# Frequency-masked attention with residual plus capacity-limited top-1 expert layer

A Trainium2 kernel in Tile, and a series of changes to it. Each change is traced through the code, then its result is given.

The kernel normalizes each batch's tokens into `xnT`, filters the query and key weights through the sigmoid frequency mask, and projects queries, keys and values for four heads at a time. The main loop runs 512 windows, eight for each block of 512 queries; each window scores two key blocks on TensorE, applies `Exp` on ScalarE, and multiplies with the values, while row maxima for later blocks run ahead on shared PSUM banks. Odd probability tiles are added to even ones by accumulating DMAs, even tiles are summed on GpSimd, and `close_steps` normalizes a finished block, projects it and adds it to `out`. The `agenda` lists place loads, projections, routing, closing steps and the expert's gather, add and scatter in chosen windows. Compute engines are pinned to program order by `InOrder` once `on` is rebound to it, and dependencies through tiles, slots and DRAM tensors such as `out` order the rest.

## The inputs

The reference program's inputs, by name, type and shape:

~~~text
L0_attn_x: float32 [4, 2048, 512]
L0_attn_w_qkv: float32 [512, 1536]
L0_attn_w_out: float32 [512, 512]
L0_attn_b_out: float32 [512]
L0_attn_mask_logits: float32 [17]
L0_ffn_w_gate: float32 [512, 8]
L0_ffn_w_expert: float32 [512, 512]
L0_ffn_b_expert: float32 [512]
~~~

## The kernel

This version passes the check below.

~~~python
import itertools
import math
from contextlib import ExitStack
from types import SimpleNamespace
import numpy as np
import concourse.bass as bass
import concourse.tile as tile
from concourse import mybir
from concourse._compat import with_exitstack
F32 = mybir.dt.float32
BF16 = mybir.dt.bfloat16
I32 = mybir.dt.int32
AF = mybir.ActivationFunctionType
ALU = mybir.AluOpType
AX = mybir.AxisListType
PSUM = bass.MemoryType.PSUM
DRAM = bass.MemoryType.DRAM
B, S, DM = 4, 2048, 512
H, DH = 16, 32
NF = DH // 2 + 1
E, CAP = 8, 100
P = 128
NT = S // P
NR = DM // P
HG = P // DH
NG = H // HG
QB = 512
NQ = S // QB
TQ = QB // P
SLOTS = E * CAP
ST = -(-SLOTS // P)
NTAB = 4
FAR = 1 << 20
EPS = 1e-5
SCALE = 1.0 / math.sqrt(DH)
WIN = 2
NW = NT // WIN
MAX_AHEAD = 40
def shape_constants():
    d = np.arange(DH)
    angle = 2.0 * np.pi * np.outer(np.arange(NF), d) / DH
    waves = np.concatenate([np.cos(angle), np.sin(angle)])
    waves[[NF, 2 * NF - 1]] = 0.0
    weight = np.full(NF, 2.0 / DH)
    weight[[0, NF - 1]] = 1.0 / DH
    weighted = waves * np.concatenate([weight, weight])[:, None]
    freq = np.stack([np.tile(weighted, (1, P // DH)), np.tile(waves, (1, P // DH))], axis=1)
    i = np.arange(P)
    eye = np.eye(P)
    upto = i[:, None] <= i[None, :]
    same_head = i[:, None] // DH == i[None, :] // DH
    square = np.stack([eye, upto, same_head], axis=1)
    falling = np.broadcast_to(E - np.arange(E), (P, E))
    token = np.arange(NT)[None, :] * P + i[:, None]
    return {
        "c_freq": freq.astype(np.float32),
        "c_square": square.astype(np.float32),
        "c_falling": np.ascontiguousarray(falling, dtype=np.float32),
        "c_token": token.astype(np.float32),
    }
class InOrder:
    def __init__(self, tc, engine):
        self.tc, self.engine = tc, engine
    def __getattr__(self, name):
        act = getattr(self.engine, name)
        def pinned(*args, **kwargs):
            before = len(self.tc.nc.cur_bb.bb.instructions)
            done = act(*args, **kwargs)
            if "dma_start" in name:
                every = self.tc.nc.cur_bb.bb.instructions
                mine = [i for i in every[before:] if i.engine == done.ins.engine and i is not done.ins]
                last = next(i for i in reversed(every[:before]) if i.engine == done.ins.engine)
                for ins in mine:
                    self.tc.add_manual_dep(
                        ins,
                        last.name,
                        mybir.DependencyInfo(mybir.DependencyClass.NoSync, mybir.DependencyReason.DATA),
                        reason="in order",
                    )
                    last = ins
            return self.tc.keep_in_program_order(done)
        return pinned
@with_exitstack
def attention_and_top1_experts(ctx: ExitStack, tc: tile.TileContext, a: dict, out: bass.AP):
    nc = tc.nc
    x = a["L0_attn_x"].rearrange("b (g t p) d -> b g p t d", t=TQ, p=P)
    o = out.rearrange("b (g t p) d -> b g p t d", t=TQ, p=P)
    w_qkv = a["L0_attn_w_qkv"].rearrange("(r p) n -> p r n", p=P)
    const = ctx.enter_context(tc.tile_pool(name="const", bufs=1))
    rows = a["L0_attn_x"].rearrange("b s d -> (b s) d")
    out_rows = out.rearrange("b s d -> (b s) d")
    dram1 = ctx.enter_context(tc.tile_pool(name="dram1", bufs=1, space=DRAM))
    scratch = ctx.enter_context(tc.tile_pool(name="scratch", bufs=2, space=DRAM))
    psum = ctx.enter_context(tc.tile_pool(name="psum", bufs=1, space=PSUM))
    array = psum.tile([P, 8, QB], F32, name="array")
    turns = itertools.cycle(range(8))
    def bank():
        return array[:, next(turns), :]
    def joined(i, j):
        if j == i + 1:
            return [(slice(0, 2), array[:, i : i + 2, :])]
        return [(slice(0, 1), array[:, i : i + 1, :]), (slice(1, 2), array[:, j : j + 1, :])]
    freq = const.tile([2 * NF, 2, P], F32, name="freq")
    nc.scalar.dma_start(out=freq, in_=a["c_freq"])
    square = const.tile([P, 3, P], F32, name="square")
    nc.scalar.dma_start(out=square, in_=a["c_square"])
    ident, upto, same_head = (square[:, j, :] for j in range(3))
    falling = const.tile([P, E], F32, name="falling")
    nc.scalar.dma_start(out=falling, in_=a["c_falling"])
    token = const.tile([P, NT], F32, name="token")
    nc.scalar.dma_start(out=token, in_=a["c_token"])
    mask = const.tile([2 * NF, 1], F32, name="mask")
    logit_col = a["L0_attn_mask_logits"].rearrange("(f o) -> f o", o=1)
    nc.scalar.dma_start(out=mask[0:NF], in_=logit_col)
    nc.scalar.dma_start(out=mask[NF : 2 * NF], in_=logit_col)
    ones = const.tile([P, P], F32, name="ones")
    nc.gpsimd.memset(ones, 1.0)
    ones_b = const.tile([P, P], BF16, name="ones_b")
    nc.gpsimd.memset(ones_b, 1.0)
    eps = const.tile([P, 1], F32, name="eps")
    nc.gpsimd.memset(eps, EPS)
    carry = const.tile([P, E], F32, name="carry")
    nc.gpsimd.memset(carry, 0.0)
    seq = ctx.enter_context(tc.tile_pool(name="seq", bufs=1))
    qkv = ctx.enter_context(tc.tile_pool(name="qkv", bufs=2))
    weights = ctx.enter_context(tc.tile_pool(name="weights", bufs=2))
    chunks = ctx.enter_context(tc.tile_pool(name="chunks", bufs=2))
    probs_pool = ctx.enter_context(tc.tile_pool(name="probs", bufs=3))
    work = ctx.enter_context(tc.tile_pool(name="work", bufs=2))
    small = ctx.enter_context(tc.tile_pool(name="small", bufs=1))
    def chunk(name):
        tag, bufs = ("y", 1) if name == "y" else ("xs", None)
        return chunks.tile([P, TQ, DM], F32, tag=tag, name=name, bufs=bufs)
    def probs(odd):
        name = "odd" if odd else "even"
        return probs_pool.tile([P, 2, 2, QB], F32, tag=name, name=name, bufs=3 if odd else 5)
    wd = [dram1.tile([P, NR, 3, P], F32, name=f"wd{c}") for c in range(NG)]
    raw = {}
    for s in range(2):
        for g in range(NR // 2):
            if g == 0:
                both = probs(s == 1)
            raw[s, g] = both[:, g]
            nc.scalar.dma_start(out=raw[s, g], in_=w_qkv[:, 2 * g : 2 * g + 2, s * DM : (s + 1) * DM])
    for c in range(NG):
        cols = slice(2 * DM + c * P, 2 * DM + (c + 1) * P)
        nc.scalar.dma_start(out=wd[c][:, :, 2, :], in_=w_qkv[:, :, cols])
    nc.scalar.activation(mask, mask, AF.Sigmoid)
    masked = work.tile([P, DM], F32, tag="num", name="masked")[0 : 2 * NF, 0:P]
    nc.vector.tensor_scalar(masked, freq[:, 0, :], mask[:, 0:1], None, ALU.mult)
    pf = bank()[:, 0:P]
    nc.tensor.matmul(pf, lhsT=masked, rhs=freq[:, 1, :], start=True, stop=True)
    filt = work.tile([P, DM], F32, tag="den", name="filt", bufs=1)[:, 0:P]
    nc.vector.tensor_tensor(filt, pf, same_head, ALU.mult)
    on = SimpleNamespace(tensor=nc.tensor, vector=nc.vector, scalar=nc.scalar, gpsimd=nc.gpsimd)
    def filter_weights(c):
        for s in range(2):
            pt, pw = bank(), bank()
            for r in range(NR):
                on.tensor.transpose(
                    pt[:, r * P : (r + 1) * P], raw[s, r // 2][:, r % 2, c * P : (c + 1) * P], ident
                )
            if s == 0:
                both = probs(c == 1)
            wt = both[:, s]
            on.scalar.copy(wt[:, 0, :], pt)
            for r in range(NR):
                at = slice(r * P, (r + 1) * P)
                on.tensor.matmul(pw[:, at], lhsT=wt[:, 0, at], rhs=filt, start=True, stop=True)
            on.scalar.copy(wt[:, 1, :], pw)
            nc.sync.dma_start(out=wd[c][:, :, s, :], in_=wt[:, 1, :].rearrange("p (r n) -> p r n", r=NR))
    xnT = seq.tile([P, NR, S], F32, name="xnT")
    def token_stage(b):
        stats = small.tile([P, NT, 6], F32, name="stats")
        mv = small.tile([P, NT, 2], F32, name="mv")
        rstd = small.tile([P, NT], F32, name="rstd")
        shift = small.tile([P, NT], F32, name="shift")
        held = {}
        def load(n, name="xs"):
            held[n] = chunk(name)
            nc.sync.dma_start(out=held[n], in_=x[b, n])
        def measure(i):
            on.vector.bn_stats(stats[:, i, :], held[i // TQ][:, i % TQ, :])
            on.vector.bn_aggr(mv[:, i, :], stats[:, i, :])
        def bias(i):
            row = held[i // TQ][:, i % TQ, :]
            on.gpsimd.tensor_tensor(row, row, b_out, ALU.add)
        def first_sums(n):
            nc.sync.dma_start(out=o[b, n], in_=held[n])
        def scale(first=0, last=NT):
            at = slice(first, last)
            on.scalar.activation(rstd[:, at], mv[:, at, 1], AF.Sqrt, bias=eps[:, 0:1])
            on.vector.reciprocal(rstd[:, at], rstd[:, at])
            on.gpsimd.tensor_tensor(shift[:, at], mv[:, at, 0], rstd[:, at], ALU.mult)
            on.gpsimd.tensor_scalar(shift[:, at], shift[:, at], -1.0, None, ALU.mult)
        def normalize(i):
            xn = held[i // TQ][:, i % TQ, :]
            on.scalar.activation(xn, xn, AF.Identity, bias=shift[:, i : i + 1], scale=rstd[:, i : i + 1])
        def turn(i):
            for j in (i, i + 1):
                px = bank()
                xn = held[j // TQ][:, j % TQ, :]
                for r in range(NR):
                    on.tensor.transpose(px[:, r * P : (r + 1) * P], xn[:, r * P : (r + 1) * P], ident)
                on.scalar.copy(xnT[:, :, j * P : (j + 1) * P], px.rearrange("p (r n) -> p r n", r=NR))
        logits = small.tile([P, NT, E], F32, name="logits")
        def score():
            pg = bank()
            for r in range(NR):
                for n in range(NQ):
                    on.tensor.matmul(
                        pg[DH * n : DH * (n + 1), :],
                        lhsT=w_gate[:, r, :],
                        rhs=xnT[:, r, n * QB : (n + 1) * QB],
                        start=(r == 0),
                        stop=(r == NR - 1),
                    )
            held["byx"] = work.tile([P, QB], F32, tag="byx", name="byx", bufs=1)
            on.scalar.copy(held["byx"], pg)
        def by_token():
            pg = bank()
            for t in range(TQ):
                at = slice(t * P, (t + 1) * P)
                on.tensor.transpose(pg[:, at], held["byx"][:, at], ident)
            on.vector.tensor_copy(
                logits.rearrange("p (n t) e -> p n t e", t=TQ),
                pg.rearrange("p (t n e) -> p n t e", t=TQ, n=NQ)[:, :, :, 0:E],
            )
        full = [P, NT, E]
        probs = small.tile(full, F32, name="probs")
        gate = small.tile([P, NT], F32, name="gate")
        first = small.tile([P, NT], F32, name="first")
        top = small.tile([P, NT], F32, name="top")
        total = small.tile([P, NT], F32, name="total")
        slot = small.tile([P, NT], I32, name="slot")
        entry = small.tile([P, NT, 2], F32, name="entry")
        chosen = small.tile(full, F32, name="chosen")
        placed = small.tile(full, F32, name="placed")
        count = small.tile([P, NT], F32, name="count")
        over = small.tile([P, NT], F32, name="over")
        def wide(row):
            return row.unsqueeze(2).to_broadcast(full)
        def in_array(of):
            copy = bank()[:, 0 : NT * E].rearrange("p (i e) -> p i e", e=E)
            on.scalar.copy(copy, of)
            return copy
        def below_top():
            on.vector.reduce_max(top, logits, axis=AX.X)
            on.gpsimd.tensor_tensor(probs, logits, wide(top), ALU.subtract)
            on.scalar.activation(probs, probs, AF.Exp)
        def divide():
            on.vector.reduce_sum(total, probs, axis=AX.X)
            on.vector.reciprocal(total, total)
            on.gpsimd.tensor_tensor(probs, probs, wide(total), ALU.mult)
        def best():
            on.vector.reduce_max(gate, probs, axis=AX.X)
            on.vector.tensor_tensor(chosen, in_array(probs), wide(gate), ALU.is_equal)
        def ranked():
            on.gpsimd.tensor_tensor(chosen, chosen, falling.unsqueeze(1).to_broadcast(full), ALU.mult)
        def first_best():
            on.vector.reduce_max(first, chosen, axis=AX.X)
            on.vector.tensor_tensor(chosen, in_array(chosen), wide(first), ALU.is_equal)
        def place():
            pp = bank()[:, 0 : NT * E]
            on.tensor.matmul(pp, lhsT=upto, rhs=chosen.rearrange("p i e -> p (i e)"), start=True, stop=False)
            before = carry.unsqueeze(1).to_broadcast(full)
            on.tensor.matmul(pp.rearrange("p (i e) -> p i e", e=E), lhsT=ones, rhs=before, start=False, stop=False)
            for i in range(NT - 1):
                later = NT - 1 - i
                on.tensor.matmul(
                    pp[:, (i + 1) * E :].rearrange("p (i e) -> p i e", e=E),
                    lhsT=ones,
                    rhs=chosen[:, i : i + 1, :].to_broadcast([P, later, E]),
                    start=False,
                    stop=(later == 1),
                )
            on.vector.tensor_tensor(placed, pp.rearrange("p (i e) -> p i e", e=E), chosen, ALU.mult)
        def carry_on():
            here = small.tile([P, E], F32, name="here")
            on.vector.reduce_sum(here, chosen.rearrange("p i e -> p e i"), axis=AX.X)
            on.gpsimd.tensor_tensor(carry, carry, here, ALU.add)
        def locate():
            on.vector.reduce_sum(count, placed, axis=AX.X)
            on.gpsimd.tensor_scalar(over, count, float(CAP), float(FAR), ALU.is_gt, ALU.mult)
            on.gpsimd.tensor_tensor(count, count, over, ALU.add)
        def note():
            on.gpsimd.tensor_scalar(over, first, -float(CAP), float(SLOTS - 1), ALU.mult, ALU.add)
            on.gpsimd.tensor_tensor(count, count, over, ALU.add)
            on.gpsimd.tensor_copy(slot, count)
            on.gpsimd.tensor_scalar(entry[:, :, 0], token, float(b * S), None, ALU.add)
            on.gpsimd.tensor_copy(entry[:, :, 1], gate)
        def enter(i):
            on.gpsimd.indirect_dma_start(
                tables[i % NTAB],
                bass.IndirectOffsetOnAxis(ap=slot[:, i : i + 1], axis=0),
                entry[:, i, :],
                None,
                bounds_check=SLOTS - 1,
                oob_is_err=False,
            )
        route = [score, by_token, below_top, divide, best, ranked, first_best, place, carry_on, locate, note]
        route += [lambda i=i: enter(i) for i in range(NT)]
        return load, measure, scale, normalize, turn, route, bias, first_sums
    qs, ks, vs = {}, {}, {}
    wg, wo = {}, {}
    def load_qkv_weights(k):
        wg[k] = weights.tile([P, NR, 3, P], F32, name="wg", bufs=1)
        nc.sync.dma_start(out=wg[k], in_=wd[k % NG])
    def load_out_weights(k):
        c = k % NG
        wo[k] = weights.tile([P, DM], F32, name="wo")
        nc.sync.dma_start(out=wo[k], in_=a["L0_attn_w_out"][c * P : (c + 1) * P, :])
    def columns(out, lhsT, rhs, **flags):
        for h in range(HG):
            at = slice(DH * h, DH * (h + 1))
            on.tensor.matmul(out[at], lhsT=lhsT[:, at], rhs=rhs, **flags)
    def query_key(k, n, s):
        cols = slice(n * QB, (n + 1) * QB)
        pq = bank()
        for r in range(NR):
            columns(pq, wg[k][:, r, s, :], xnT[:, r, cols], start=(r == 0), stop=(r == NR - 1))
        if s == 0:
            qs[k, n] = qkv.tile([P, QB], F32, tag="q", name="q", bufs=5)
            on.scalar.copy(qs[k, n], pq)
        else:
            if n == 0:
                ks[k] = qkv.tile([P, S], F32, tag="k", name="k")
            on.scalar.copy(ks[k][:, cols], pq)
    def value(k, n):
        if n == 0:
            vs[k] = qkv.tile([P, NT, P], F32, tag="v", name="v")
        pv = bank()
        for t in range(TQ):
            i = n * TQ + t
            tok = slice(t * P, (t + 1) * P)
            for r in range(NR):
                columns(
                    pv[:, tok],
                    xnT[:, r, i * P : (i + 1) * P],
                    wg[k][:, r, 2, :],
                    start=(r == 0),
                    stop=(r == NR - 1),
                )
        on.scalar.copy(vs[k][:, n * TQ : (n + 1) * TQ, :], pv.rearrange("p (t d) -> p t d", t=TQ))
    def projections(k):
        order = [(query_key, 0, 1), (query_key, 0, 0)]
        order += [(query_key, n, 1) for n in range(1, NQ)] + [(query_key, 1, 0)]
        order += [(value, n) for n in range(NQ)] + [(query_key, n, 0) for n in range(2, NQ)]
        return [lambda f=f, at=at: f(k, *at) for f, *at in order]
    stream = [
        (k, n, m, t, u)
        for k in range(B * NG)
        for n in range(NQ)
        for m in range(NQ)
        for t in range(TQ)
        for u in (1, 0)
    ]
    parts, negms = {}, {}
    full_blocks = []
    def max_matmuls(item, half):
        k, n, m, t, u = item
        for h in range(2):
            at = DH * (2 * u + h)
            on.tensor.matmul(
                array[:, half[h], :],
                lhsT=qs[k, n][at : at + DH, t * P : (t + 1) * P],
                rhs=ks[k][at : at + DH, m * QB : (m + 1) * QB],
                start=True,
                stop=True,
            )
    def max_reduce(item, half):
        k, n, m, t, u = item
        if (k, n) not in parts:
            parts[k, n] = small.tile([P, HG, TQ, NQ], F32, name="part", bufs=2)
        for heads, scored in joined(*half):
            part = parts[k, n][:, 2 * u : 2 * u + 2, t, m]
            on.vector.reduce_max(part[:, heads], scored, axis=AX.X)
        if (m, t, u) == (NQ - 1, TQ - 1, 0):
            full_blocks.append((k, n))
    negs = {}
    def max_negate(k, n):
        negs[k, n] = small.tile([P, HG * TQ], F32, name="neg")
        part = parts.pop((k, n)).rearrange("p h t m -> p (h t) m")
        on.vector.tensor_reduce(negs[k, n], part, AX.X, ALU.max, negate=True)
    def max_close(k, n):
        pn = bank()[0 : HG * TQ, 0:P]
        on.tensor.matmul(pn, lhsT=negs.pop((k, n)), rhs=ident, start=True, stop=True)
        rest = small.tile([HG * TQ, P], F32, name="rest")
        row = small.tile([HG * TQ, 3, P], BF16, name="row", bufs=2)
        on.scalar.copy(rest, pn)
        on.gpsimd.tensor_copy(row[:, 0, :], rest)
        for i in (1, 2):
            on.gpsimd.tensor_tensor(rest, rest, row[:, i - 1, :], ALU.subtract)
            on.gpsimd.tensor_copy(row[:, i, :], rest)
        negms[k, n] = qkv.tile([P, QB], BF16, tag="negm", name="negm", bufs=3)
        for i in range(3):
            nc.sync.dma_start(out=negms[k, n][i::DH, :], in_=row[:, i, :])
    taken = {}
    def expert_steps():
        def begin():
            w_exp = chunk("w_exp")
            nc.sync.dma_start(out=w_exp, in_=a["L0_ffn_w_expert"].rearrange("(r p) n -> p r n", p=P))
            b_exp = work.tile([P, DM], F32, tag="b_exp", name="b_exp", bufs=1)
            nc.sync.dma_start(out=b_exp, in_=a["L0_ffn_b_expert"].partition_broadcast(P))
            entries = small.tile([P, NTAB, ST, 2], F32, name="entries")
            for i, table in enumerate(tables):
                nc.sync.dma_start(out=entries[:, i], in_=table.rearrange("(t p) c -> p t c", p=P))
            entry = small.tile([P, ST, 2], F32, name="entry1")
            for i, op in enumerate((ALU.min, ALU.max)):
                on.vector.tensor_reduce(
                    entry[:, :, i], entries[:, :, :, i].rearrange("p n t -> p t n"), AX.X, op
                )
            who = small.tile([P, ST], I32, name="who")
            on.vector.tensor_copy(who, entry[:, :, 0])
            xg = [chunk("xg"), small.tile([P, ST - TQ, DM], F32, name="xg1")]
            for half in xg:
                on.gpsimd.memset(half, 0.0)
            mv = small.tile([P, ST, 2], F32, name="mv1")
            index = [bass.IndirectOffsetOnAxis(ap=who[:, i : i + 1], axis=0) for i in range(ST)]
            bound = {"bounds_check": B * S - 1, "oob_is_err": False}
            taken.update(mv=mv, w_exp=w_exp, b_exp=b_exp, entry=entry, index=index, bound=bound, xg=xg)
        def row(i):
            return taken["xg"][i // TQ][:, i % TQ, :]
        def fetch(i):
            on.gpsimd.indirect_dma_start(row(i), None, rows, taken["index"][i], **taken["bound"])
        def measure(i):
            stats = small.tile([P, 6], F32, name="stats1")
            on.vector.bn_stats(stats, row(i))
            on.vector.bn_aggr(taken["mv"][:, i, :], stats)
        def scale():
            rstd = small.tile([P, ST], F32, name="rstd1")
            on.scalar.activation(rstd, taken["mv"][:, :, 1], AF.Sqrt, bias=eps[:, 0:1])
            on.vector.reciprocal(rstd, rstd)
            shift = small.tile([P, ST], F32, name="shift1")
            on.gpsimd.tensor_tensor(shift, taken["mv"][:, :, 0], rstd, ALU.mult)
            on.gpsimd.tensor_scalar(shift, shift, -1.0, None, ALU.mult)
            taken.update(rstd=rstd, shift=shift)
        def expert(i):
            if i >= 2:
                at = slice(i - 2, i - 1)
                pe = bank()
                for r in range(NR):
                    on.tensor.matmul(
                        pe,
                        lhsT=taken["xt"][:, r * P : (r + 1) * P],
                        rhs=taken["w_exp"][:, r, :],
                        start=(r == 0),
                        stop=(r == NR - 1),
                    )
                on.vector.tensor_tensor(row(i - 2), pe, taken["b_exp"], ALU.add)
            if 1 <= i <= ST:
                px = bank()
                for r in range(NR):
                    on.tensor.transpose(px[:, r * P : (r + 1) * P], row(i - 1)[:, r * P : (r + 1) * P], ident)
                taken["xt"] = work.tile([P, QB], F32, tag="byx", name="xt", bufs=1)
                on.scalar.copy(taken["xt"], px)
            if i >= 2:
                on.scalar.activation(row(i - 2), row(i - 2), AF.Copy, scale=taken["entry"][:, at, 1])
            if i < ST:
                at = slice(i, i + 1)
                on.scalar.activation(
                    row(i), row(i), AF.Identity, bias=taken["shift"][:, at], scale=taken["rstd"][:, at]
                )
        return begin, fetch, measure, scale, expert
    def gather_row(i):
        taken["sum"] = work.tile([P, DM], F32, tag="byx", name="yg", bufs=1)
        on.gpsimd.indirect_dma_start(taken["sum"], None, out_rows, taken["index"][i], **taken["bound"])
    def add_row(i):
        row = taken["xg"][i // TQ][:, i % TQ, :]
        on.gpsimd.tensor_tensor(row, row, taken["sum"], ALU.add)
    def scatter_row(i):
        row = taken["xg"][i // TQ][:, i % TQ, :]
        on.gpsimd.indirect_dma_start(out_rows, taken["index"][i], row, None, **taken["bound"])
    def scores(k, n, j, u, half):
        for h in range(2):
            at = DH * (2 * u + h)
            on.tensor.matmul(
                half[h],
                lhsT=ks[k][at : at + DH, j * P : (j + 1) * P],
                rhs=qs[k, n][at : at + DH, :],
                start=False,
                stop=True,
            )
    def shift(k, n, u, half):
        for h in range(2):
            at = DH * (2 * u + h)
            on.tensor.matmul(
                half[h],
                lhsT=ones_b[at : at + 3, :],
                rhs=negms[k, n][at : at + 3, :],
                start=True,
                stop=False,
            )
    def four_heads(out, weights, pr, **flags):
        for h in range(HG):
            at = slice(DH * h, DH * (h + 1))
            on.tensor.matmul(out[at], lhsT=weights(at), rhs=pr[:, h // 2, h % 2, :], **flags)
    def products(k, n, j, tile, num):
        po = bank()
        four_heads(po, lambda at: vs[k][:, j, at], tile, start=True, stop=True)
        if j == 0:
            on.scalar.copy(num, po)
        else:
            on.vector.tensor_tensor(num, num, po, ALU.add)
    def row_sums(tiles):
        pf = bank()
        for tile in tiles:
            four_heads(pf, lambda at: ones[:, 0:DH], tile, start=tile is tiles[0], stop=tile is tiles[-1])
        return pf
    def project(k, ot, t):
        pj = bank()
        columns(pj, ot[:, t * P : (t + 1) * P], wo[k], start=True, stop=True)
        return pj
    def close_steps(k, n, num, acc):
        b = k // NG
        held = {}
        def fold():
            den = work.tile([P, QB], F32, tag="den", name="den", bufs=1)
            on.scalar.copy(den, row_sums([acc]))
            held["sums"] = scratch.tile([HG, QB], F32, name="sums")
            nc.sync.dma_start(out=held["sums"], in_=den[0::DH, :])
        def fetch():
            held["few"] = small.tile([P, HG * QB // P], F32, name="few", bufs=2)
            nc.sync.dma_start(out=held["few"], in_=held["sums"].rearrange("h (c e) -> (h c) e", e=HG * QB // P))
        def invert():
            on.vector.reciprocal(held["few"], held["few"])
            held["inverse"] = scratch.tile([HG, QB], F32, name="inverse")
            nc.sync.dma_start(
                out=held["inverse"].rearrange("h (c e) -> (h c) e", e=HG * QB // P), in_=held["few"]
            )
        def spread():
            held["factor"] = work.tile([P, QB], F32, tag="factor", name="factor", bufs=1)
            for h in range(HG):
                nc.sync.dma_start(
                    out=held["factor"][DH * h : DH * (h + 1)], in_=held["inverse"][h].partition_broadcast(DH)
                )
        def divide():
            held["ot"] = work.tile([P, QB], F32, tag="ot", name="ot", bufs=1)
            on.gpsimd.tensor_tensor(held["ot"], num, held["factor"], ALU.mult)
        def result(t):
            if t == 0:
                held["y"] = chunk("y")
            on.scalar.copy(held["y"][:, t, :], project(k, held["ot"], t))
        def add():
            on.gpsimd.dma_start(out=o[b, n], in_=held["y"], accum_op=ALU.add)
        steps = [(2, fold), (3, fetch), (4, invert), (5, spread), (7, divide)]
        return steps + [(8, result, 0), (8, result, 1), (9, result, 2), (9, result, 3), (10, add)]
    def close_last(k, n, num, tiles, y):
        b = k // NG
        pf = row_sums(tiles)
        ot = work.tile([P, QB], F32, tag="factor", name="ot", bufs=1)
        den = work.tile([P, QB], F32, tag="den", name="den", bufs=1)
        for t in range(TQ):
            cols = slice(t * P, (t + 1) * P)
            on.vector.reciprocal(den[:, cols], pf[:, cols])
            on.gpsimd.tensor_tensor(ot[:, cols], num[:, cols], den[:, cols], ALU.mult)
        for t in range(TQ):
            on.vector.tensor_tensor(y[:, t, :], y[:, t, :], project(k, ot, t), ALU.add)
            if t % 2 == 1:
                nc.sync.dma_start(out=o[b, n, :, t - 1 : t + 1, :], in_=y[:, t - 1 : t + 1, :])
    load, measure, scale, normalize, turn, first_route, first_bias, first_sums = token_stage(0)
    for n in range(NQ):
        tiles = range(n * TQ, (n + 1) * TQ)
        load(n, "y" if n == 2 else "xs")
        for i in tiles:
            measure(i)
        scale(tiles[0], tiles[-1] + 1)
        for i in tiles:
            normalize(i)
            if i % 2 == 1:
                turn(i - 1)
        if n == 0:
            filter_weights(0)
            load_qkv_weights(0)
    w_gate = const.tile([P, NR, DH], F32, name="w_gate")
    nc.gpsimd.memset(w_gate, 0.0)
    nc.scalar.dma_start(out=w_gate[:, :, 0:E], in_=a["L0_ffn_w_gate"].rearrange("(r p) e -> p r e", p=P))
    b_out = const.tile([P, DM], F32, name="b_out")
    nc.scalar.dma_start(out=b_out, in_=a["L0_attn_b_out"].partition_broadcast(P))
    tables = [dram1.tile([ST * P, 2], F32, name=f"table{i}") for i in range(NTAB)]
    nobody = const.tile([P, ST, 2], F32, name="nobody")
    nc.gpsimd.memset(nobody, 0.0)
    nc.gpsimd.memset(nobody[:, :, 0], float(FAR))
    for table in tables:
        nc.sync.dma_start(out=table.rearrange("(t p) c -> p t c", p=P), in_=nobody)
    load_out_weights(0)
    first_projections = projections(0)
    for step in first_projections[:2]:
        step()
    ahead, first_projections = first_projections[2:7], first_projections[7:]
    on.tensor, on.vector, on.scalar, on.gpsimd = (
        InOrder(tc, engine) for engine in (nc.tensor, nc.vector, nc.scalar, nc.gpsimd)
    )
    closing = {}
    for i, item in enumerate(stream[:MAX_AHEAD]):
        if i % 4 == 0 and ahead:
            ahead.pop(0)()
        if i % 10 == 9 and i < 30:
            filter_weights(i // 10 + 1)
        if i == 30:
            early = small.tile([P, 1], F32, name="early")
            on.scalar.activation(early, eps, AF.Exp)
        half = next(turns), next(turns)
        max_matmuls(item, half)
        max_reduce(item, half)
        while full_blocks:
            closing[i + 2] = full_blocks.pop(0)
            max_negate(*closing[i + 2])
        if i in closing:
            max_close(*closing[i])
    GW = NQ * NW
    agenda = [[] for _ in range(B * NG * GW + 2 * NW)]
    def at(window, step, *args):
        agenda[window].append(lambda: step(*args))
    stage = {}
    def begin_stage(b):
        stage["all"] = token_stage(b)
    def in_stage(which, *args):
        stage["all"][which](*args)
    def follow_route(i):
        stage["all"][5][i]()
    def place_experts(start):
        begin, fetch, measure, scale, expert = expert_steps()
        first = start + 18
        at(first, begin)
        for i in range(ST):
            at(first + 1 + i, fetch, i)
            at(first + 3 + i, measure, i)
        at(first + 11, scale)
        for i in range(ST + 2):
            at(first + 12 + i, expert, i)
        for i in range(ST):
            free = start + GW + i * NW + 11
            for step in (gather_row, add_row, scatter_row):
                at(free, step, i)
                free += 1
    def plan(k):
        b, c = divmod(k, NG)
        start = k * GW
        if k == 0:
            for i, step in enumerate(first_projections):
                at(i, step)
            for i, step in enumerate(first_route):
                at(NW + i, step)
            for n in range(NQ):
                at(1 + 4 * n, load, n)
                for i in range(TQ):
                    at(3 + 4 * n + i // 2, first_bias, n * TQ + i)
                at(5 + 4 * n, first_sums, n)
        if k == (B - 1) * NG:
            place_experts(start)
        if k + 1 == B * NG:
            return
        at(start + GW // 2, load_out_weights, k + 1)
        if k + 2 < B * NG:
            at(start + GW - 1, load_qkv_weights, k + 2)
        if k == 0:
            at(len(first_projections), load_qkv_weights, 1)
        first, last = len(first_projections) + 2 if k == 0 else 0, GW - 1
        if c == NG - 2 and b + 1 < B:
            at(start + 10, begin_stage, b + 1)
            for n in range(NQ):
                at(start + 11 + 4 * n, in_stage, 0, n)
                at(start + 18 + 4 * n, in_stage, 7, n)
            for i in range(NT):
                at(start + 13 + i, in_stage, 1, i)
                at(start + 14 + i, in_stage, 6, i)
            at(start + GW - 2, in_stage, 2)
            at(start + GW - 2, in_stage, 0, 0)
            at(start + GW - 1, in_stage, 0, 1)
        elif c == NG - 1:
            for n in (2, 3):
                at(start + 2 * n - 1, in_stage, 0, n)
            for i in range(NT):
                at(start + i // 2 + i // 8, in_stage, 3, i)
                if i % 2 == 1:
                    at(start + i // 2 + i // 8 + 1, in_stage, 4, i - 1)
            for i in range(len(first_route)):
                at(start + 10 + i, follow_route, i)
            first, last = 10, GW - 1
        steps = projections(k + 1)
        for i, step in enumerate(steps):
            at(start + first + (last - first) * i // len(steps), step)
    def pair(first, second):
        on.gpsimd.dma_start(out=first, in_=second, accum_op=ALU.add)
    def add_to(tile, sum_before):
        for u in range(2):
            on.gpsimd.tensor_tensor(tile[:, u], tile[:, u], sum_before[:, u], ALU.add)
    pairs, adds = {}, {}
    left = None
    window = 0
    maxima = stream[MAX_AHEAD:]
    for k in range(B * NG):
        plan(k)
        for n in range(NQ):
            num = work.tile([P, QB], F32, tag="num", name="num")
            tiles = {}
            for w in range(NW):
                even, odd = w * WIN, w * WIN + 1
                if window in pairs:
                    pair(*pairs.pop(window))
                if window in adds:
                    add_to(*adds.pop(window))
                here = agenda[window]
                cut = (len(here) + 1) // 2
                for j in (even, odd):
                    tiles[j] = probs(j == odd)
                    for u in range(2):
                        half = bank(), bank()
                        mate = maxima.pop(0) if maxima else None
                        shift(k, n, u, half)
                        if mate:
                            mh = next(turns), next(turns)
                            max_matmuls(mate, mh)
                        scores(k, n, j, u, half)
                        for h in range(2):
                            on.scalar.activation(tiles[j][:, u, h, :], half[h], AF.Exp, scale=SCALE)
                        if mate:
                            max_reduce(mate, mh)
                    while full_blocks:
                        block = full_blocks.pop(0)
                        max_negate(*block)
                        at(window + 1, max_close, *block)
                    if left:
                        products(*left)
                    left = k, n, j, tiles[j], num
                    for step in here[:cut] if j == even else here[cut:]:
                        step()
                last = (k, n) == (B * NG - 1, NQ - 1)
                if not last or w < NW - 1:
                    pairs[window + 1] = tiles[even], tiles[odd]
                    if 0 < w and not (last and w == NW - 2):
                        adds[window + 2] = tiles[even], tiles[even - WIN]
                if last and w == NW - 2:
                    y = chunk("xs")
                    nc.sync.dma_start(out=y, in_=o[B - 1, n])
                window += 1
            if not last:
                for after, *step in close_steps(k, n, num, tiles[NT - WIN]):
                    at(window + after, *step)
    products(*left)
    for step in agenda[window]:
        step()
    close_last(k, n, num, [tiles[j] for j in (NT - 6, NT - 4, NT - 2, NT - 1)], y)
    for steps in agenda[window + 1 :]:
        for step in steps:
            step()
_INS = [
    "L0_attn_x",
    "L0_attn_w_qkv",
    "L0_attn_w_out",
    "L0_attn_b_out",
    "L0_attn_mask_logits",
    "L0_ffn_w_gate",
    "L0_ffn_w_expert",
    "L0_ffn_b_expert",
]
def kernel(**inputs):
    import concourse.bacc as bacc
    from concourse.bass_utils import run_bass_kernel_spmd
    nc = bacc.Bacc("TRN2", target_bir_lowering=False, num_devices=1)
    host = {n: np.ascontiguousarray(inputs[n]) for n in _INS}
    host.update(shape_constants())
    arrays, args = {}, {}
    for name, value in host.items():
        arrays[f"in_{name}_dram"] = value
        args[name] = nc.dram_tensor(
            f"in_{name}_dram", value.shape, mybir.dt.from_np(value.dtype), kind="ExternalInput"
        ).ap()
    out = nc.dram_tensor("out_0_dram", (B, S, DM), F32, kind="ExternalOutput").ap()
    with tile.TileContext(nc) as tc:
        attention_and_top1_experts(tc, args, out)
    r = run_bass_kernel_spmd(nc, [arrays], core_ids=[0])
    return r.results[0]["out_0_dram"]
~~~

## The check

Each version is built for the chip and then run in the instruction-level simulator with its race detector on. The run must end, and the outputs must be finite and agree with the reference within bounds. A version can fail by a data race (a PSUM bank conflict among them), a semaphore race, a deadlock, NaN or inf, wrong values, a read of memory that it has not written, or a refusal by the build. The simulator fills memory that was never written with NaN and refuses most reads of bytes that still belong to an earlier tile. Tile gives a tile its slot at its first write; tiles of one tag take their slots in the order in which the code first writes them, while other ready work may be reordered; a deadlock over slots is found when the kernel is built.

## Change 1, to the kernel above

~~~diff
--- before.py
+++ after.py
@@ -572,9 +572,8 @@
         if n == 0:
             filter_weights(0)
             load_qkv_weights(0)
-    w_gate = const.tile([P, NR, DH], F32, name="w_gate")
-    nc.gpsimd.memset(w_gate, 0.0)
-    nc.scalar.dma_start(out=w_gate[:, :, 0:E], in_=a["L0_ffn_w_gate"].rearrange("(r p) e -> p r e", p=P))
+    w_gate = const.tile([P, NR, E], F32, name="w_gate")
+    nc.scalar.dma_start(out=w_gate, in_=a["L0_ffn_w_gate"].rearrange("(r p) e -> p r e", p=P))
     b_out = const.tile([P, DM], F32, name="b_out")
     nc.scalar.dma_start(out=b_out, in_=a["L0_attn_b_out"].partition_broadcast(P))
     tables = [dram1.tile([ST * P, 2], F32, name=f"table{i}") for i in range(NTAB)]
@@ -608,6 +607,7 @@
             max_negate(*closing[i + 2])
         if i in closing:
             max_close(*closing[i])
+    load_qkv_weights(1)
     GW = NQ * NW
     agenda = [[] for _ in range(B * NG * GW + 2 * NW)]
     def at(window, step, *args):
@@ -630,7 +630,7 @@
         for i in range(ST + 2):
             at(first + 12 + i, expert, i)
         for i in range(ST):
-            free = start + GW + i * NW + 11
+            free = start + GW + i * NW + 10
             for step in (gather_row, add_row, scatter_row):
                 at(free, step, i)
                 free += 1
~~~

The change narrows `w_gate` to `E` columns without the memset, adds an early `load_qkv_weights(1)`, and moves the `gather_row`, `add_row`, `scatter_row` series one window earlier. Two things are to be checked: whether the columns of `w_gate` match the partitions of `pg` that `score` writes, and whether no `add` to the same rows of `out` falls between a `gather_row` and its `scatter_row`.

`score` writes `pg[DH * n : DH * (n + 1), :]`, 32 partitions for each of four values of `n`. Its `lhsT=w_gate[:, r, :]` is now 128 × 8, because `w_gate` is declared `[P, NR, E]`. A matmul computes `lhsT.T @ rhs`, as the Trainium skill's page "TensorE: Matmul & The Clock Gate" states, so 8 stationary columns give 8 output rows where 32 are named. `score` heads `first_route`, which `at(NW + i, step)` puts in window 8, and its first matmul cannot be built.

`place_experts` runs in `plan(12)` at window 384, so the first `gather_row` goes to window 384 + 32 + 10 = 426 and its `scatter_row` to 428. The block that ends at window 416 queues its `add` at 416 + 10 = 426, behind the gather in the same list. This `add` into batch 3 falls inside the span, and a gathered row of that block would be scattered back without it. Window 8 is traced long before window 426, so the shape mismatch is met first and ends the build.

Verdict: the build refuses it.

Result: the version was refused by the build.

~~~text
AssertionError: matmul output partition dimension mismatch: expected 8 (lhsT free dimension), but got 32
  line 728, in attention_and_top1_experts: step()
  line 614, in <lambda>: agenda[window].append(lambda: step(*args))
  line 211, in score: on.tensor.matmul(
  line 68, in pinned: done = act(*args, **kwargs)
~~~

## Change 2, to the kernel above

~~~diff
--- before.py
+++ after.py
@@ -204,28 +204,28 @@
                     on.tensor.transpose(px[:, r * P : (r + 1) * P], xn[:, r * P : (r + 1) * P], ident)
                 on.scalar.copy(xnT[:, :, j * P : (j + 1) * P], px.rearrange("p (r n) -> p r n", r=NR))
         logits = small.tile([P, NT, E], F32, name="logits")
-        def score():
-            pg = bank()
-            for r in range(NR):
-                for n in range(NQ):
+        def score(n):
+            if n > 0:
+                pg = bank()
+                for t in range(TQ):
+                    on.tensor.transpose(
+                        pg[:, t * E : (t + 1) * E], held["byx"][0:E, t * P : (t + 1) * P], ident[0:E, 0:E]
+                    )
+                on.vector.tensor_copy(
+                    logits[:, (n - 1) * TQ : n * TQ, :], pg[:, 0 : TQ * E].rearrange("p (t e) -> p t e", e=E)
+                )
+            if n < NQ:
+                pg = bank()
+                for r in range(NR):
                     on.tensor.matmul(
-                        pg[DH * n : DH * (n + 1), :],
+                        pg[0:E, :],
                         lhsT=w_gate[:, r, :],
                         rhs=xnT[:, r, n * QB : (n + 1) * QB],
                         start=(r == 0),
                         stop=(r == NR - 1),
                     )
-            held["byx"] = work.tile([P, QB], F32, tag="byx", name="byx", bufs=1)
-            on.scalar.copy(held["byx"], pg)
-        def by_token():
-            pg = bank()
-            for t in range(TQ):
-                at = slice(t * P, (t + 1) * P)
-                on.tensor.transpose(pg[:, at], held["byx"][:, at], ident)
-            on.vector.tensor_copy(
-                logits.rearrange("p (n t) e -> p n t e", t=TQ),
-                pg.rearrange("p (t n e) -> p n t e", t=TQ, n=NQ)[:, :, :, 0:E],
-            )
+                held["byx"] = work.tile([P, QB], F32, tag="byx", name="byx", bufs=1)
+                on.scalar.copy(held["byx"][0:E, :], pg[0:E, :])
         full = [P, NT, E]
         probs = small.tile(full, F32, name="probs")
         gate = small.tile([P, NT], F32, name="gate")
@@ -298,7 +298,8 @@
                 bounds_check=SLOTS - 1,
                 oob_is_err=False,
             )
-        route = [score, by_token, below_top, divide, best, ranked, first_best, place, carry_on, locate, note]
+        route = [lambda n=n: score(n) for n in range(NQ + 1)]
+        route += [below_top, divide, best, ranked, first_best, place, carry_on, locate, note]
         route += [lambda i=i: enter(i) for i in range(NT)]
         return load, measure, scale, normalize, turn, route, bias, first_sums
     qs, ks, vs = {}, {}, {}
~~~

The change splits `score` into `NQ + 1` steps that each handle one block of tokens on `E` partitions, absorbs `by_token`, and lengthens `route`. Two things are to be checked: whether the columns of `w_gate` match the partitions of `pg[0:E, :]` in each matmul, and whether every `enter` of the longer `route` comes before `expert_steps` reads `tables`.

`score(n)` now writes `pg[0:E, :]`, which is 8 partitions of one bank. Its `lhsT=w_gate[:, r, :]` still comes from `w_gate = const.tile([P, NR, DH], F32, name="w_gate")`, so it has 32 columns: 8 filled by the DMA and 24 left at zero by the memset. A matmul yields one output partition for each stationary column, and a zero column yields a row of zeros, not no row. Thirty-two rows therefore meet an output of 8 partitions. `score(0)` skips its transposes because `n > 0` is false, so this matmul is the first instruction of the step in window 8, and it is rejected as it is traced.

`route` has 5 + 9 + 16 = 30 entries. For batch 3, `plan(11)` starts at window 352 and puts entry `i` at 352 + 10 + `i`, so the last `enter` stands in window 391. `begin`, which reads `tables`, stands at 384 + 18 = 402. That order is right, but the build stops at the matmul.

Verdict: the build refuses it.

Result: the version was refused by the build.

~~~text
AssertionError: matmul output partition dimension mismatch: expected 32 (lhsT free dimension), but got 8
  line 615, in <lambda>: agenda[window].append(lambda: step(*args))
  line 301, in <lambda>: route = [lambda n=n: score(n) for n in range(NQ + 1)]
  line 220, in score: on.tensor.matmul(
  line 68, in pinned: done = act(*args, **kwargs)
~~~

## Change 3, to the kernel above

~~~diff
--- before.py
+++ after.py
@@ -543,12 +543,12 @@
             on.scalar.copy(held["y"][:, t, :], project(k, held["ot"], t))
         def add():
             on.gpsimd.dma_start(out=o[b, n], in_=held["y"], accum_op=ALU.add)
-        steps = [(2, fold), (3, fetch), (4, invert), (5, spread), (7, divide)]
-        return steps + [(8, result, 0), (8, result, 1), (9, result, 2), (9, result, 3), (10, add)]
+        steps = [(2, fold), (3, fetch), (4, invert), (5, spread), (6, divide)]
+        return steps + [(7, result, 0), (7, result, 1), (8, result, 2), (8, result, 3), (9, add)]
     def close_last(k, n, num, tiles, y):
         b = k // NG
         pf = row_sums(tiles)
-        ot = work.tile([P, QB], F32, tag="factor", name="ot", bufs=1)
+        ot = work.tile([P, QB], F32, tag="ot", name="ot")
         den = work.tile([P, QB], F32, tag="den", name="den", bufs=1)
         for t in range(TQ):
             cols = slice(t * P, (t + 1) * P)
~~~

The change runs `divide`, `result` and `add` of `close_steps` one window earlier and gives `ot` in `close_last` the tag `ot` with the pool's default `bufs`. Two things are to be checked: whether the two allocations under tag `ot` agree on a slot count that the build accepts, and whether `divide` still reads `factor` only after `spread` has filled it.

`divide` allocates `held["ot"] = work.tile([P, QB], F32, tag="ot", name="ot", bufs=1)`, which asks for one slot. `close_last` now asks for `work.tile([P, QB], F32, tag="ot", name="ot")` with no `bufs`, so it takes the default of `tc.tile_pool(name="work", bufs=2)`, which is two. Tiles of one tag in one pool share one set of slots, so the tag can have only one count, and 1 and 2 contradict each other. The first `divide` is traced in window 8 + 6 = 14 and sets the count to one. `close_last` is called after all 512 windows, and its first tile request brings the other count. The pool cannot satisfy both, and the build is refused there.

`spread` stands five windows after a block's end and fills `factor` with four DMAs, one for each group of 32 partitions. `divide` stands at six and reads `held["factor"]` later in program order, so its read waits for all four transfers. The shift leaves that place intact.

Verdict: the build refuses it.

Result: the version was refused by the build.

~~~text
AssertionError: In a pool, same tags must have the same bufs, align_bytes and offset, but bufs 2 != 1 or align_bytes 32 != 32 or offset None != None for ot
  line 772, in kernel: attention_and_top1_experts(tc, args, out)
  line 744, in attention_and_top1_experts: close_last(k, n, num, [tiles[j] for j in (NT - 6, NT - 4, NT - 2, NT - 1)], y)
  line 551, in close_last: ot = work.tile([P, QB], F32, tag="ot", name="ot")
~~~

## Change 4, to the kernel above

~~~diff
--- before.py
+++ after.py
@@ -125,7 +125,7 @@
     qkv = ctx.enter_context(tc.tile_pool(name="qkv", bufs=2))
     weights = ctx.enter_context(tc.tile_pool(name="weights", bufs=2))
     chunks = ctx.enter_context(tc.tile_pool(name="chunks", bufs=2))
-    probs_pool = ctx.enter_context(tc.tile_pool(name="probs", bufs=3))
+    probs_pool = ctx.enter_context(tc.tile_pool(name="probs", bufs=2))
     work = ctx.enter_context(tc.tile_pool(name="work", bufs=2))
     small = ctx.enter_context(tc.tile_pool(name="small", bufs=1))
     def chunk(name):
@@ -133,7 +133,7 @@
         return chunks.tile([P, TQ, DM], F32, tag=tag, name=name, bufs=bufs)
     def probs(odd):
         name = "odd" if odd else "even"
-        return probs_pool.tile([P, 2, 2, QB], F32, tag=name, name=name, bufs=3 if odd else 5)
+        return probs_pool.tile([P, 2, 2, QB], F32, tag=name, name=name, bufs=2 if odd else 3)
     wd = [dram1.tile([P, NR, 3, P], F32, name=f"wd{c}") for c in range(NG)]
     raw = {}
     for s in range(2):
~~~

The change cuts the `even` tag of `probs_pool` from five slots to three and the `odd` tag from three to two. Two things are to be checked: whether the last reader of each `even` tile, `fold` included, can run without waiting for the tile that takes its slot, and whether `raw` and the `wt` tiles of `filter_weights` fit the remaining slots.

Block 1 starts at window 8. `tiles[14]` of block 0, written in window 7, is the `acc` that `fold` reads in window 8 + 2 = 10. `tiles[0]` and `tiles[2]` of block 1, written in windows 8 and 9, are read by `add_to` in windows 11 and 12. All three `even` slots are taken when the `Exp` of `u` = 0 in window 10 first writes `tiles[4]`.

That `Exp` waits for a slot. On TensorE `fold` stands behind `products`, whose `bank()` is the ninth turn counted from `half` of `u` = 0, hence the same one of eight banks; that bank is free only after the waiting `Exp` has read it. `InOrder` keeps `fold` behind `products`. On GpSimd `add_to` of window 11 stands behind `pair(*pairs.pop(window))`, which accumulates into `tiles[4]`. Every holder waits for the blocked write, so the circle closes.

`raw` and the `wt` tiles fit: `even` serves `raw` and three `wt` in turn, the third in the slot that the first leaves once its DMA to `wd` has read it, and `odd` serves `raw` plus one.

Verdict: it deadlocks.

Result: the version deadlocked.

~~~text
DeadlockException: Deadlock detected!
Tile wo_4439 (needed by I-4440, InstDMACopy from kernel.py::312) is waiting for a slot of tag 'wo' (without tag= or offset=, a tile's tag is its name) of pool 'weights' (bufs=2); all of that tag's slots are held by wo_2040, wo_336.
Tile wg_3263 (needed by I-3264, InstDMACopy from kernel.py::308) is waiting for a slot of tag 'wg' (without tag= or offset=, a tile's tag is its name) of pool 'weights' (bufs=1); all of that tag's slots are held by wg_1261.
Tile xs_6366 (needed by I-6367, InstDMACopy from kernel.py::181) is waiting for a slot of tag 'xs' (without tag= or offset=, a tile's tag is its name) of pool 'chunks' (bufs=2); all of that tag's slots are held by xs_1531, xs_1775.
[cut]
~~~

## Change 5, to the kernel above

~~~diff
--- before.py
+++ after.py
@@ -204,28 +204,28 @@
                     on.tensor.transpose(px[:, r * P : (r + 1) * P], xn[:, r * P : (r + 1) * P], ident)
                 on.scalar.copy(xnT[:, :, j * P : (j + 1) * P], px.rearrange("p (r n) -> p r n", r=NR))
         logits = small.tile([P, NT, E], F32, name="logits")
-        def score():
-            pg = bank()
-            for r in range(NR):
-                for n in range(NQ):
+        def score(n):
+            if n > 0:
+                pg = bank()
+                for t in range(TQ):
+                    on.tensor.transpose(
+                        pg[:, t * E : (t + 1) * E], held["byx"][0:E, t * P : (t + 1) * P], ident[0:E, 0:E]
+                    )
+                on.vector.tensor_copy(
+                    logits[:, (n - 1) * TQ : n * TQ, :], pg[:, 0 : TQ * E].rearrange("p (t e) -> p t e", e=E)
+                )
+            if n < NQ:
+                pg = bank()
+                for r in range(NR):
                     on.tensor.matmul(
-                        pg[DH * n : DH * (n + 1), :],
+                        pg[0:E, :],
                         lhsT=w_gate[:, r, :],
                         rhs=xnT[:, r, n * QB : (n + 1) * QB],
                         start=(r == 0),
                         stop=(r == NR - 1),
                     )
-            held["byx"] = work.tile([P, QB], F32, tag="byx", name="byx", bufs=1)
-            on.scalar.copy(held["byx"], pg)
-        def by_token():
-            pg = bank()
-            for t in range(TQ):
-                at = slice(t * P, (t + 1) * P)
-                on.tensor.transpose(pg[:, at], held["byx"][:, at], ident)
-            on.vector.tensor_copy(
-                logits.rearrange("p (n t) e -> p n t e", t=TQ),
-                pg.rearrange("p (t n e) -> p n t e", t=TQ, n=NQ)[:, :, :, 0:E],
-            )
+                held["byx"] = work.tile([P, QB], F32, tag="byx", name="byx", bufs=1)
+                on.scalar.copy(held["byx"][0:E, :], pg[0:E, :])
         full = [P, NT, E]
         probs = small.tile(full, F32, name="probs")
         gate = small.tile([P, NT], F32, name="gate")
@@ -298,7 +298,8 @@
                 bounds_check=SLOTS - 1,
                 oob_is_err=False,
             )
-        route = [score, by_token, below_top, divide, best, ranked, first_best, place, carry_on, locate, note]
+        route = [lambda n=n: score(n) for n in range(NQ + 1)]
+        route += [below_top, divide, best, ranked, first_best, place, carry_on, locate, note]
         route += [lambda i=i: enter(i) for i in range(NT)]
         return load, measure, scale, normalize, turn, route, bias, first_sums
     qs, ks, vs = {}, {}, {}
@@ -572,9 +573,8 @@
         if n == 0:
             filter_weights(0)
             load_qkv_weights(0)
-    w_gate = const.tile([P, NR, DH], F32, name="w_gate")
-    nc.gpsimd.memset(w_gate, 0.0)
-    nc.scalar.dma_start(out=w_gate[:, :, 0:E], in_=a["L0_ffn_w_gate"].rearrange("(r p) e -> p r e", p=P))
+    w_gate = const.tile([P, NR, E], F32, name="w_gate")
+    nc.scalar.dma_start(out=w_gate, in_=a["L0_ffn_w_gate"].rearrange("(r p) e -> p r e", p=P))
     b_out = const.tile([P, DM], F32, name="b_out")
     nc.scalar.dma_start(out=b_out, in_=a["L0_attn_b_out"].partition_broadcast(P))
     tables = [dram1.tile([ST * P, 2], F32, name=f"table{i}") for i in range(NTAB)]
~~~

The change splits `score` into `NQ + 1` steps, one block of tokens at a time on `E` partitions, absorbs `by_token`, and narrows `w_gate` to `E` columns without a memset. Two things are to be checked: whether the transposes of `held["byx"][0:E]` put each token's scores in its place in `logits`, and whether the longer `route` finishes before `tables` are read.

`w_gate` is `[P, NR, E]` and the DMA fills all 8 columns, so each matmul gives 8 rows, matching `pg[0:E, :]`. Column `t * P + p` of block `n` in `byx` is token (4`n` + `t`) · 128 + `p`. `score(n + 1)` transposes `held["byx"][0:E, t * P : (t + 1) * P]` with an 8 × 8 identity into `pg[:, t * E : (t + 1) * E]`, 128 partitions by 8 columns. The copy puts these at `logits[:, (n - 1) * TQ : n * TQ, :]` for the step's own `n`, so each token lands on partition `p` and index 4`n` + `t`, the layout of `c_token`. The transposes precede the new `byx` tile in each step, so its single slot passes on in order.

`route` has 5 + 9 + 16 = 30 entries. Batch 0 uses windows 8 to 37. Batches 1 to 3 use `start + 10 + i` with `start` 96, 224 and 352, so the last `enter` stands in window 391. `begin` reads `tables` in window 384 + 18 = 402, and its DMA reads wait for the table writes traced before it.

Verdict: it passes the check.

Result: the version passed the check.

## Change 6, on top of change 5

~~~diff
--- before.py
+++ after.py
@@ -125,7 +125,7 @@
     qkv = ctx.enter_context(tc.tile_pool(name="qkv", bufs=2))
     weights = ctx.enter_context(tc.tile_pool(name="weights", bufs=2))
     chunks = ctx.enter_context(tc.tile_pool(name="chunks", bufs=2))
-    probs_pool = ctx.enter_context(tc.tile_pool(name="probs", bufs=3))
+    probs_pool = ctx.enter_context(tc.tile_pool(name="probs", bufs=2))
     work = ctx.enter_context(tc.tile_pool(name="work", bufs=2))
     small = ctx.enter_context(tc.tile_pool(name="small", bufs=1))
     def chunk(name):
@@ -133,7 +133,7 @@
         return chunks.tile([P, TQ, DM], F32, tag=tag, name=name, bufs=bufs)
     def probs(odd):
         name = "odd" if odd else "even"
-        return probs_pool.tile([P, 2, 2, QB], F32, tag=name, name=name, bufs=3 if odd else 5)
+        return probs_pool.tile([P, 2, 2, QB], F32, tag=name, name=name, bufs=2 if odd else 3)
     wd = [dram1.tile([P, NR, 3, P], F32, name=f"wd{c}") for c in range(NG)]
     raw = {}
     for s in range(2):
@@ -240,10 +240,6 @@
         over = small.tile([P, NT], F32, name="over")
         def wide(row):
             return row.unsqueeze(2).to_broadcast(full)
-        def in_array(of):
-            copy = bank()[:, 0 : NT * E].rearrange("p (i e) -> p i e", e=E)
-            on.scalar.copy(copy, of)
-            return copy
         def below_top():
             on.vector.reduce_max(top, logits, axis=AX.X)
             on.gpsimd.tensor_tensor(probs, logits, wide(top), ALU.subtract)
@@ -254,12 +250,12 @@
             on.gpsimd.tensor_tensor(probs, probs, wide(total), ALU.mult)
         def best():
             on.vector.reduce_max(gate, probs, axis=AX.X)
-            on.vector.tensor_tensor(chosen, in_array(probs), wide(gate), ALU.is_equal)
+            on.vector.tensor_tensor(chosen, probs, wide(gate), ALU.is_equal)
         def ranked():
             on.gpsimd.tensor_tensor(chosen, chosen, falling.unsqueeze(1).to_broadcast(full), ALU.mult)
         def first_best():
             on.vector.reduce_max(first, chosen, axis=AX.X)
-            on.vector.tensor_tensor(chosen, in_array(chosen), wide(first), ALU.is_equal)
+            on.vector.tensor_tensor(chosen, chosen, wide(first), ALU.is_equal)
         def place():
             pp = bank()[:, 0 : NT * E]
             on.tensor.matmul(pp, lhsT=upto, rhs=chosen.rearrange("p i e -> p (i e)"), start=True, stop=False)
@@ -305,7 +301,7 @@
     qs, ks, vs = {}, {}, {}
     wg, wo = {}, {}
     def load_qkv_weights(k):
-        wg[k] = weights.tile([P, NR, 3, P], F32, name="wg", bufs=1)
+        wg[k] = weights.tile([P, NR, 3, P], F32, name="wg")
         nc.sync.dma_start(out=wg[k], in_=wd[k % NG])
     def load_out_weights(k):
         c = k % NG
@@ -536,7 +532,7 @@
                     out=held["factor"][DH * h : DH * (h + 1)], in_=held["inverse"][h].partition_broadcast(DH)
                 )
         def divide():
-            held["ot"] = work.tile([P, QB], F32, tag="ot", name="ot", bufs=1)
+            held["ot"] = work.tile([P, QB], F32, tag="ot", name="ot")
             on.gpsimd.tensor_tensor(held["ot"], num, held["factor"], ALU.mult)
         def result(t):
             if t == 0:
@@ -544,12 +540,12 @@
             on.scalar.copy(held["y"][:, t, :], project(k, held["ot"], t))
         def add():
             on.gpsimd.dma_start(out=o[b, n], in_=held["y"], accum_op=ALU.add)
-        steps = [(2, fold), (3, fetch), (4, invert), (5, spread), (7, divide)]
-        return steps + [(8, result, 0), (8, result, 1), (9, result, 2), (9, result, 3), (10, add)]
+        steps = [(2, fold), (3, fetch), (4, invert), (5, spread), (6, divide)]
+        return steps + [(7, result, 0), (7, result, 1), (8, result, 2), (8, result, 3), (9, add)]
     def close_last(k, n, num, tiles, y):
         b = k // NG
         pf = row_sums(tiles)
-        ot = work.tile([P, QB], F32, tag="factor", name="ot", bufs=1)
+        ot = work.tile([P, QB], F32, tag="ot", name="ot")
         den = work.tile([P, QB], F32, tag="den", name="den", bufs=1)
         for t in range(TQ):
             cols = slice(t * P, (t + 1) * P)
@@ -608,6 +604,7 @@
             max_negate(*closing[i + 2])
         if i in closing:
             max_close(*closing[i])
+    load_qkv_weights(1)
     GW = NQ * NW
     agenda = [[] for _ in range(B * NG * GW + 2 * NW)]
     def at(window, step, *args):
@@ -630,7 +627,7 @@
         for i in range(ST + 2):
             at(first + 12 + i, expert, i)
         for i in range(ST):
-            free = start + GW + i * NW + 11
+            free = start + GW + i * NW + 10
             for step in (gather_row, add_row, scatter_row):
                 at(free, step, i)
                 free += 1
@@ -653,10 +650,8 @@
             return
         at(start + GW // 2, load_out_weights, k + 1)
         if k + 2 < B * NG:
-            at(start + GW - 1, load_qkv_weights, k + 2)
-        if k == 0:
-            at(len(first_projections), load_qkv_weights, 1)
-        first, last = len(first_projections) + 2 if k == 0 else 0, GW - 1
+            at(start + GW // 2, load_qkv_weights, k + 2)
+        first, last = len(first_projections) if k == 0 else 0, GW - 1
         if c == NG - 2 and b + 1 < B:
             at(start + 10, begin_stage, b + 1)
             for n in range(NQ):
@@ -677,15 +672,15 @@
                     at(start + i // 2 + i // 8 + 1, in_stage, 4, i - 1)
             for i in range(len(first_route)):
                 at(start + 10 + i, follow_route, i)
-            first, last = 10, GW - 1
+            first, last = 10, GW
         steps = projections(k + 1)
         for i, step in enumerate(steps):
             at(start + first + (last - first) * i // len(steps), step)
     def pair(first, second):
         on.gpsimd.dma_start(out=first, in_=second, accum_op=ALU.add)
-    def add_to(tile, sum_before):
+    def add_to(acc, tile):
         for u in range(2):
-            on.gpsimd.tensor_tensor(tile[:, u], tile[:, u], sum_before[:, u], ALU.add)
+            on.gpsimd.tensor_tensor(acc[:, u], acc[:, u], tile[:, u], ALU.add)
     pairs, adds = {}, {}
     left = None
     window = 0
@@ -694,7 +689,8 @@
         plan(k)
         for n in range(NQ):
             num = work.tile([P, QB], F32, tag="num", name="num")
-            tiles = {}
+            acc = probs_pool.tile([P, 2, 2, QB], F32, tag="acc", name="acc")
+            tiles = {0: acc}
             for w in range(NW):
                 even, odd = w * WIN, w * WIN + 1
                 if window in pairs:
@@ -704,7 +700,8 @@
                 here = agenda[window]
                 cut = (len(here) + 1) // 2
                 for j in (even, odd):
-                    tiles[j] = probs(j == odd)
+                    if j > 0:
+                        tiles[j] = probs(j == odd)
                     for u in range(2):
                         half = bank(), bank()
                         mate = maxima.pop(0) if maxima else None
~~~

The change gives each block's first tile its own `acc` tag, shrinks `even` and `odd`, double-buffers `wg` and `ot`, drops `in_array`, and shifts closing, weight-loading and expert steps. Two things are to be checked: whether three `even` slots cover every tile up to its read in `fold` or `close_last`, and whether no `add` falls between a `gather_row` and its `scatter_row`.

`adds` still names `tiles[even], tiles[even - WIN]`, so a tile written in window v is last read by `add_to` at the head of window v + 3, before that window writes its own. Windows v to v + 2 hold three slots. The exception is `tiles[14]`, written in window 8q + 7 and kept until `fold` in 8q + 10. There the other `even` tiles are `tiles[2]` and `tiles[4]`, since `tiles[0]` uses the tag `acc`; the count is again 3. In the last block `tiles[10]`, `tiles[12]` and `tiles[14]` stay for `close_last`, and `add_to` in window 511 has freed `tiles[8]`. Seven 8 KiB probability tiles replace eight, which pays for the second `wg` of 6 KiB and the second `ot` of 2 KiB.

`add` stands nine windows after a block's end, so its window leaves remainder 1 modulo 8. `gather_row` at `start + GW + i * NW + 10` leaves 2, `add_row` 3 and `scatter_row` 4. Each span closes before the next remainder 1, so it contains no `add`.

Verdict: it passes the check.

Result: the version passed the check.

## Change 7, on top of change 6

~~~diff
--- before.py
+++ after.py
@@ -727,18 +727,18 @@
                 if not last or w < NW - 1:
                     pairs[window + 1] = tiles[even], tiles[odd]
                     if 0 < w and not (last and w == NW - 2):
-                        adds[window + 2] = tiles[even], tiles[even - WIN]
+                        adds[window + 2] = acc, tiles[even]
                 if last and w == NW - 2:
                     y = chunk("xs")
                     nc.sync.dma_start(out=y, in_=o[B - 1, n])
                 window += 1
             if not last:
-                for after, *step in close_steps(k, n, num, tiles[NT - WIN]):
+                for after, *step in close_steps(k, n, num, acc):
                     at(window + after, *step)
     products(*left)
     for step in agenda[window]:
         step()
-    close_last(k, n, num, [tiles[j] for j in (NT - 6, NT - 4, NT - 2, NT - 1)], y)
+    close_last(k, n, num, [acc, *(tiles[j] for j in (NT - 4, NT - 2, NT - 1))], y)
     for steps in agenda[window + 1 :]:
         for step in steps:
             step()
~~~

The change makes `add_to` accumulate every later even tile into `acc`, and passes `acc` to `close_steps` and `close_last` in place of the last tile of the chain. Two things are to be checked: whether `acc` and the tiles given to `close_last` count each key block exactly once, and whether `products` reads `acc` as block 0's probabilities before any sum enters it.

`pairs[window + 1]` adds each odd tile to its even partner, so window 8q + 1 gives `acc` key blocks 0 and 1. For `w` = 1 to 7, `adds[window + 2] = acc, tiles[even]` adds tiles 2 to 14 one window after their own pairing. The last of these stands in window 8q + 9 and `fold` reads `acc` in 8q + 10, so sixteen blocks enter once. In the final block, `w` = 6 and 7 schedule no add: `acc` covers blocks 0 to 11, `tiles[12]` includes 13 by its pair, and tiles 14 and 15 are passed singly. That is 12 + 2 + 1 + 1 = 16.

`left` delays `products` by one tile, so block 0's products are traced at `j` = 1 of window 8q. The `pair` into `acc` comes at the head of window 8q + 1, and its write waits for the matmuls' earlier read. Of the two `acc` slots, one serves windows 8q to 8q + 10 and the other starts at 8q + 8; the first is wanted again at 8q + 16.

Verdict: it passes the check.

Result: the version passed the check.

## Change 8, on top of change 5

~~~diff
--- before.py
+++ after.py
@@ -224,8 +224,17 @@
                         start=(r == 0),
                         stop=(r == NR - 1),
                     )
-                held["byx"] = work.tile([P, QB], F32, tag="byx", name="byx", bufs=1)
-                on.scalar.copy(held["byx"][0:E, :], pg[0:E, :])
+            held["byx"] = work.tile([P, QB], F32, tag="byx", name="byx", bufs=1)
+            on.scalar.copy(held["byx"], pg)
+        def by_token():
+            pg = bank()
+            for t in range(TQ):
+                at = slice(t * P, (t + 1) * P)
+                on.tensor.transpose(pg[:, at], held["byx"][:, at], ident)
+            on.vector.tensor_copy(
+                logits.rearrange("p (n t) e -> p n t e", t=TQ),
+                pg.rearrange("p (t n e) -> p n t e", t=TQ, n=NQ)[:, :, :, 0:E],
+            )
         full = [P, NT, E]
         probs = small.tile(full, F32, name="probs")
         gate = small.tile([P, NT], F32, name="gate")
~~~

The change makes every `score(n)` step, the final one included, copy a whole `pg` bank into a new `byx` tile, and defines `by_token` again without listing it in `route`. Two things are to be checked: whether every element of `pg` that the copy reads has been written, and whether `held["byx"][0:E]` holds the previous block's scores when `score(n)` transposes it.

`array` is one PSUM tile of eight banks, and `bank()` returns a slice of it. Each probability tile takes eight turns, two for `half` and two for `mh` at each `u`, and every one receives full 128 × 512 matmuls from `shift` and `scores` or from `max_matmuls`. `score(0)` first stands in window 8, so windows 0 to 7 have written all eight banks whole. `score(n)` renews `pg[0:E, :]`, and `score(4)` renews 32 columns. The Trainium skill's page "PSUM — Partial Sum Buffer" states that starting a group clears status bits and not data, so the rest of the bank stays readable.

For `n` = 1 to 4 the step begins with transposes of `held["byx"][0:E, ...]` and rebinds `held["byx"]` at its end. The step before copied `pg` after its four matmuls had filled rows 0 to 7, so those rows are block `n` - 1's scores. The new copy waits for the single `byx` slot until the transposes have read it. Stale rows 8 to 127 lie outside the transposed slice.

Verdict: it passes the check.

Result: the version passed the check.
